# Weight and bias staging at start-up: quarter-row weight loads, small transpose with scattered copies, regrouped dot columns, staging moved into the last x slot

A Trainium2 kernel in raw Bass, reviewed for correctness before it was run.

## The reference

~~~python
import numpy as np
import jax
import jax.numpy as jnp
def _softmax(x, axis=-1):
    return jax.nn.softmax(x, axis=axis)
def _gelu(x):
    return jax.nn.gelu(x, approximate=True)
def _silu(x):
    return jax.nn.silu(x)
def _sigmoid(x):
    return jax.nn.sigmoid(x)
def _layernorm(x, axis=-1, eps=1e-5):
    m = jnp.mean(x, axis=axis, keepdims=True)
    v = jnp.var(x, axis=axis, keepdims=True)
    return (x - m) / jnp.sqrt(v + eps)
def _scatter_add(tgt, idx, src, axis=0):
    return tgt.at[idx].add(src)
def _segment_sum(src, seg, n):
    return jax.ops.segment_sum(src, seg, n)
kernel_name = 'mk_rec_standalone_d1_rec_5a872a'
def setup_inputs(seed: int = 0):
    np.random.seed(seed)
    _w = jnp.asarray
    def _rec_inputs():
        import jax
        import jax.numpy as jnp
        _rk = jax.random.key(seed)
        r_inputs = -7.10856e-05 + 0.999911 * jax.random.normal(jax.random.fold_in(_rk, 1), (16384, 4096), jnp.float32)
        return r_inputs
    r_inputs = _rec_inputs()
    def _L0_rec_setup():
        import jax, jax.numpy as jnp
        import numpy as np
        B, D, L = (16384, 4096, 6)
        key = jax.random.key(seed)
        k_x, k_w = jax.random.split(key)
        inputs = jax.random.normal(k_x, (B, D), dtype=jnp.float32)
        bound = float(np.sqrt(6.0 / (D + 1)))
        w = jax.random.uniform(k_w, (L, D, 1), dtype=jnp.float32, minval=-bound, maxval=bound)
        b = jnp.zeros((L, D), dtype=jnp.float32)
        return {'inputs': inputs, 'w': w, 'b': b}
    _L0_rec_all = _L0_rec_setup()
    _L0_rec_in = {k: v for k, v in _L0_rec_all.items() if k in ('w', 'b', )}
    del _L0_rec_all
    return {
        "r_inputs": r_inputs,
        "L0_rec_w": _L0_rec_in["w"],
        "L0_rec_b": _L0_rec_in["b"],
    }
def reference(r_inputs, L0_rec_w, L0_rec_b):
    import jax
    import jax.numpy as jnp
    def _L0_rec_ref(inputs, w, b):
        import jax, jax.numpy as jnp
        import numpy as np
        B, D, L = (16384, 4096, 6)
        x0 = inputs
        def step(x, wb):
            wi, bi = wb
            xw = jnp.matmul(x, wi)
            x_new = x0 * xw + bi + x
            return (x_new, None)
        x, _ = jax.lax.scan(step, inputs, (w, b))
        return x
    y = _L0_rec_ref(r_inputs, L0_rec_w, L0_rec_b)
    return y
_drawn_inputs = setup_inputs
def setup_inputs(seed=0):
    import zlib
    import numpy as np
    out = dict(_drawn_inputs(seed))
    spreads = {'L0_rec_b': (0.0, 0.1)}
    factors = {}
    for name, (base, spread) in spreads.items():
        noise = np.random.default_rng([zlib.crc32(name.encode()), seed]).standard_normal(out[name].shape)
        drawn = base * np.exp(spread * noise) if base else spread * noise
        out[name] = jnp.asarray(drawn.astype(out[name].dtype))
    for name, factor in factors.items():
        out[name] = (out[name] * factor).astype(out[name].dtype)
    return out
~~~

## The kernel before

This version passed the check below.

~~~python
from contextlib import ExitStack
import concourse.bass as bass
from concourse import mybir
F32 = mybir.dt.float32
ALU = mybir.AluOpType
ACT = mybir.ActivationFunctionType
P = 128
Q = 32
G = P // Q
TB = 2
BR = 4
KM = 2
NCHUNK = 4
LP = 8
BANK = 512
HALF_BANKS = 4
S = 16
PIECES = 4
def cross_network(nc, x, w, b, out):
    rows, D = x.shape
    L = w.shape[0]
    n_tiles = rows // P
    n_batches = n_tiles // TB
    n_slots = BR * TB
    n_rounds = n_batches // BR
    CH = D // NCHUNK
    KB = CH // Q
    HALF = HALF_BANKS * BANK
    n_halves = D // HALF
    assert L <= LP and G * LP == Q and n_tiles % n_slots == 0 and D % HALF == 0 and CH % (Q * G) == 0
    SW = D // S
    PW = D // PIECES
    QW = D // G
    w_rows = w.rearrange("l d a -> l (d a)")
    w_strips = w.rearrange("l (s n) a -> (l s) (n a)", s=S)
    b_strips = b.rearrange("l (s n) -> (l s) n", s=S)
    with ExitStack() as ctx:
        def sb(name, shape):
            return ctx.enter_context(nc.sbuf_tensor(name, shape, F32))
        def ps(name, shape):
            return ctx.enter_context(nc.psum_tensor(name, shape, F32))
        def sem(name):
            return ctx.enter_context(nc.semaphore(name))
        tiles = sb("tiles", [P, n_slots, D])
        blocks = sb("blocks", [P, NCHUNK, TB, CH])
        weights = sb("weights", [P, D // Q, Q])
        c_last = sb("c_last", [P, D])
        ones = sb("ones", [P, P])
        strips_w = sb("strips_w", [L * S, SW])
        strips_b = sb("strips_b", [L * S, SW])
        earlier = sb("earlier", [L * S, L * S])
        of_layer = sb("of_layer", [L * S, LP])
        cw_part = sb("cw_part", [L * S, 1])
        cw_diag = sb("cw_diag", [L * S, LP])
        cw = sb("cw", [P, LP])
        group_mask = sb("group_mask", [P, G])
        identity = sb("identity", [P, P])
        b_quarters = sb("b_quarters", [P, QW])
        layer_sel = sb("layer_sel", [P, KM, LP])
        spread = sb("spread", [P, TB, KM, G, Q])
        growth = sb("growth", [P, TB, LP])
        scale = sb("scale", [P, 2, TB, LP])
        w_stage = tiles[:, n_slots - 1, :]
        dots = ps("dots", [P, TB, KM, Q])
        turned = ps("turned", [P, TB, LP])
        scratch = ps("scratch", [P, G, BANK])
        strips_c = ps("strips_c", [L * S, SW])
        cw_all = ps("cw_all", [P, LP])
        x_landed = [sem(f"x_landed{s}") for s in range(n_slots)]
        y_stored = [sem(f"y_stored{s}") for s in range(n_slots)]
        w_landed = [sem(f"w_landed{g}") for g in range(G)]
        b_landed = [sem(f"b_landed{j}") for j in range(G)]
        strips_w_landed = sem("strips_w_landed")
        strips_b_landed = sem("strips_b_landed")
        stage_zeroed = sem("stage_zeroed")
        ones_ready = sem("ones_ready")
        zeros_ready = sem("zeros_ready")
        masks_built = sem("masks_built")
        weights_ready = sem("weights_ready")
        group_mask_ready = sem("group_mask_ready")
        layer_sel_ready = sem("layer_sel_ready")
        strips_c_ready = sem("strips_c_ready")
        strips_summed = sem("strips_summed")
        cw_diag_ready = sem("cw_diag_ready")
        cw_all_ready = sem("cw_all_ready")
        cw_ready = sem("cw_ready")
        scratch_filled = sem("scratch_filled")
        scratch_copied = sem("scratch_copied")
        blocks_ready = sem("blocks_ready")
        blocks_used = sem("blocks_used")
        dots_spread = sem("dots_spread")
        turned_ready = sem("turned_ready")
        growth_ready = sem("growth_ready")
        scale_ready = sem("scale_ready")
        tiles_done = sem("tiles_done")
        block = ctx.enter_context(nc.Block())
        @block.sync
        def _(sp):
            for s in range(n_slots):
                if s == n_slots - 1:
                    sp.wait_ge(weights_ready, 1)
                sp.dma_start(tiles[:, s, :], x[s * P:(s + 1) * P, :]).then_inc(x_landed[s], 16)
            for n in range(n_slots, n_tiles):
                s = n % n_slots
                sp.wait_ge(y_stored[s], n // n_slots * 16)
                sp.dma_start(tiles[:, s, :], x[n * P:(n + 1) * P, :]).then_inc(x_landed[s], 16)
        @block.gpsimd
        def _(pool):
            nc.gpsimd.memset(w_stage[:, 0:D // 2], 0.0).then_inc(stage_zeroed, 1)
            nc.gpsimd.memset(earlier[:], 0.0).then_inc(zeros_ready, 1)
            for d in range(1, L):
                pool.wait_ge(zeros_ready, d)
                nc.gpsimd.affine_select(out=earlier[:], in_=earlier[:], compare_op=ALU.not_equal, fill=1.0,
                                        base=d * S, pattern=[[-1, L * S]],
                                        channel_multiplier=1).then_inc(zeros_ready, 1)
            nc.gpsimd.memset(identity[:], 0.0).then_inc(masks_built, 1)
            pool.wait_ge(masks_built, 1)
            nc.gpsimd.affine_select(out=identity[:], in_=identity[:], compare_op=ALU.not_equal, fill=1.0,
                                    base=0, pattern=[[-1, P]], channel_multiplier=1).then_inc(masks_built, 1)
            pool.wait_ge(ones_ready, 1)
            nc.gpsimd.affine_select(out=of_layer[:], in_=ones[0:L * S, 0:LP], compare_op=ALU.is_ge, fill=0.0,
                                    base=0, pattern=[[-S, LP]], channel_multiplier=1).then_inc(masks_built, 1)
            pool.wait_ge(masks_built, 3)
            nc.gpsimd.affine_select(out=of_layer[:], in_=of_layer[:], compare_op=ALU.is_ge, fill=0.0,
                                    base=S - 1, pattern=[[S, LP]], channel_multiplier=-1).then_inc(masks_built, 1)
        @block.scalar
        def _(act):
            for j in range(G):
                act.dma_start(b_quarters[j * Q:j * Q + L, :], b[:, j * QW:(j + 1) * QW]).then_inc(b_landed[j], 16)
            act.dma_start(strips_b[:], b_strips).then_inc(strips_b_landed, 16)
            act.dma_start(strips_w[:], w_strips).then_inc(strips_w_landed, 16)
            act.wait_ge(stage_zeroed, 2)
            for g in range(G):
                at = g * Q + g
                act.dma_start(w_stage[at:at + G * (L - 1) + 1:G, :], w_rows).then_inc(w_landed[g], 16)
            c_halves = c_last[:].rearrange("p (j h n) -> p j h n", j=G, h=n_halves)
            for h in range(n_halves):
                act.wait_ge(scratch_filled, h + 1)
                nc.scalar.copy(c_halves[:, :, h, :], scratch[:]).then_inc(scratch_copied, 1)
            act.wait_ge(cw_all_ready, 1)
            nc.scalar.copy(cw[:], cw_all[:]).then_inc(cw_ready, 1)
            def spread_dots(batch):
                act.wait_ge(blocks_used, (batch + 1) * NCHUNK)
                if batch == 0:
                    act.wait_ge(group_mask_ready, 1)
                for g in range(G):
                    nc.scalar.activation(spread[:, :, :, g, :], dots[:], ACT.Copy,
                                         scale=group_mask[:, g:g + 1]).then_inc(dots_spread, 1)
            def make_growth(batch):
                act.wait_ge(turned_ready, batch + 1)
                if batch > 0:
                    act.wait_ge(scale_ready, batch * TB)
                nc.scalar.activation(growth[:], turned[:], ACT.Identity,
                                     bias=ones[:, 0:1]).then_inc(growth_ready, 1)
            def store(n):
                act.wait_ge(tiles_done, n + 1)
                act.dma_start(out[n * P:(n + 1) * P, :], tiles[:, n % n_slots, :]).then_inc(y_stored[n % n_slots], 16)
            spread_dots(0)
            make_growth(0)
            for batch in range(1, n_batches):
                store((batch - 1) * TB)
                spread_dots(batch)
                store((batch - 1) * TB + 1)
                make_growth(batch)
            for n in range(TB * PIECES):
                s = n_slots - TB + n // PIECES
                at = slice(n % PIECES * PW, (n % PIECES + 1) * PW)
                act.wait_ge(tiles_done, n_tiles - TB + n + 1)
                act.dma_start(out[(n_tiles - n_slots + s) * P:(n_tiles - n_slots + s + 1) * P, at],
                              tiles[:, s, at]).then_inc(y_stored[s], 16)
            for s in range(n_slots):
                last_stores = 1 if s < n_slots - TB else PIECES
                act.wait_ge(y_stored[s], 16 * (n_rounds - 1 + last_stores))
        @block.vector
        def _(dve):
            nc.vector.memset(w_stage[:, D // 2:D], 0.0).then_inc(stage_zeroed, 1)
            nc.vector.memset(ones[:], 1.0).then_inc(ones_ready, 1)
            def transpose_tile(t):
                dve.wait_ge(x_landed[t], 16)
                for c in range(NCHUNK):
                    last = nc.vector.transpose(blocks[:, c, t, :], tiles[:, t, c * CH:(c + 1) * CH])
                    if t == TB - 1:
                        last.then_inc(blocks_ready, 1)
            for g in range(G):
                dve.wait_ge(w_landed[g], 16)
            dve.wait_ge(stage_zeroed, 2)
            nc.vector.transpose(weights[:].rearrange("p k q -> p (k q)"), w_stage).then_inc(weights_ready, 1)
            transpose_tile(0)
            dve.wait_ge(strips_w_landed, 16)
            dve.wait_ge(strips_c_ready, 1)
            nc.vector.tensor_tensor_reduce(out=strips_w[:], in0=strips_c[:], in1=strips_w[:],
                                           scale=1.0, scalar=0.0, op0=ALU.mult, op1=ALU.add,
                                           accum_out=cw_part[:]).then_inc(strips_summed, 1)
            dve.wait_ge(strips_summed, 1)
            dve.wait_ge(masks_built, 4)
            nc.vector.tensor_scalar(cw_diag[:], of_layer[:], cw_part[:, 0:1], None, ALU.mult).then_inc(cw_diag_ready, 1)
            nc.vector.reduce_sum(group_mask[:], identity[:].rearrange("p (i g) -> p g i", g=G),
                                 mybir.AxisListType.X).then_inc(group_mask_ready, 1)
            nc.vector.reduce_sum(layer_sel[:],
                                 identity[:].rearrange("p (a m l g) -> p m l a g", m=KM, l=LP, g=G),
                                 mybir.AxisListType.XY).then_inc(layer_sel_ready, 1)
            for t in range(1, TB):
                transpose_tile(t)
            def transpose_chunks(batch, chunks):
                at = batch * TB % n_slots
                for c in chunks:
                    dve.wait_ge(blocks_used, (batch - 1) * NCHUNK + c + 1)
                    nc.vector.transpose(blocks[:, c, :, :].rearrange("p t n -> p (t n)"),
                                        tiles[:, at:at + TB, c * CH:(c + 1) * CH]
                                        ).then_inc(blocks_ready, 1)
            def scan(batch):
                dve.wait_ge(growth_ready, batch + 1)
                for t in range(TB):
                    nc.vector.tensor_tensor_scan(scale[:, batch % 2, t, 0:L], growth[:, t, 0:L], cw[:, 0:L],
                                                 1.0, ALU.mult, ALU.add).then_inc(scale_ready, 1)
            def finish(batch, t):
                s = (batch * TB + t) % n_slots
                dve.wait_ge(scale_ready, batch * TB + t + 1)
                nc.vector.scalar_tensor_tensor(out=tiles[:, s, :], in0=tiles[:, s, :],
                                               scalar=scale[:, batch % 2, t, L - 1:L], in1=c_last[:],
                                               op0=ALU.mult, op1=ALU.add).then_inc(tiles_done, 1)
            for batch in range(1, n_batches):
                for n in range(batch * TB, (batch + 1) * TB):
                    dve.wait_ge(x_landed[n % n_slots], (n // n_slots + 1) * 16)
                transpose_chunks(batch, range(0, NCHUNK // 2))
                if batch == 1:
                    dve.wait_ge(scratch_copied, n_halves)
                    dve.wait_ge(cw_ready, 1)
                scan(batch - 1)
                finish(batch - 1, 0)
                transpose_chunks(batch, range(NCHUNK // 2, NCHUNK))
                finish(batch - 1, 1)
            scan(n_batches - 1)
            dve.wait_ge(scale_ready, n_tiles)
            for n in range(TB * PIECES):
                t = n // PIECES
                s = n_slots - TB + t
                at = slice(n % PIECES * PW, (n % PIECES + 1) * PW)
                nc.vector.scalar_tensor_tensor(out=tiles[:, s, at], in0=tiles[:, s, at],
                                               scalar=scale[:, (n_batches - 1) % 2, t, L - 1:L], in1=c_last[:, at],
                                               op0=ALU.mult, op1=ALU.add).then_inc(tiles_done, 1)
        @block.tensor
        def _(pe):
            pe.wait_ge(ones_ready, 1)
            for h in range(n_halves):
                if h >= 1:
                    pe.wait_ge(scratch_copied, h)
                for j in range(G):
                    if h == 0:
                        pe.wait_ge(b_landed[j], 16)
                    last = nc.tensor.matmul(scratch[:, j, :], ones[j * Q:j * Q + L, :],
                                            b_quarters[j * Q:j * Q + L, h * BANK:(h + 1) * BANK],
                                            start=True, stop=True, tile_position=(j * Q, 0))
                last.then_inc(scratch_filled, 1)
            pe.wait_ge(strips_b_landed, 16)
            pe.wait_ge(zeros_ready, L)
            nc.tensor.matmul(strips_c[:], earlier[:], strips_b[:], start=True, stop=True).then_inc(strips_c_ready, 1)
            pe.wait_ge(cw_diag_ready, 1)
            nc.tensor.matmul(cw_all[:], ones[0:L * S, :], cw_diag[:], start=True, stop=True).then_inc(cw_all_ready, 1)
            pe.wait_ge(weights_ready, 1)
            parts = G // KM
            def batch_dots(batch, first=False):
                if not first:
                    pe.wait_ge(dots_spread, batch * G)
                for c in range(NCHUNK):
                    pe.wait_ge(blocks_ready, batch * NCHUNK + c + 1)
                    for k in range(0, KB, KM):
                        i = k // KM % parts
                        at = i * KM * Q
                        last = nc.tensor.matmul(dots[at:at + KM * Q, :, :, :],
                                                weights[:, c * KB + k:c * KB + k + KM, :],
                                                blocks[:, c, :, k * Q:(k + KM) * Q],
                                                start=(c == 0 and k < parts * KM),
                                                stop=(c == NCHUNK - 1 and k >= KB - parts * KM),
                                                tile_position=(0, at))
                    last.then_inc(blocks_used, 1)
                pe.wait_ge(dots_spread, batch * G + G)
                if not first:
                    pe.wait_ge(growth_ready, batch)
                else:
                    pe.wait_ge(layer_sel_ready, 1)
                for t in range(TB):
                    for m in range(KM):
                        last = nc.tensor.matmul(turned[:, t, :], spread[:, t, m, :, :], layer_sel[:, m, :],
                                                start=(m == 0), stop=(m == KM - 1))
                last.then_inc(turned_ready, 1)
            batch_dots(0, first=True)
            with pe.Fori(1, n_batches) as n:
                batch_dots(n)
_INS = ["r_inputs", "L0_rec_w", "L0_rec_b"]
def kernel(**inputs):
    import numpy as _np
    import concourse.bacc as _bacc
    from concourse import mybir as _mybir
    from concourse.bass_utils import run_bass_kernel_spmd as _run
    nc = _bacc.Bacc("TRN2", target_bir_lowering=False, num_devices=1)
    arrays, args = {}, []
    for name in _INS:
        a = _np.ascontiguousarray(inputs[name])
        arrays[f"in_{name}_dram"] = a
        args.append(nc.dram_tensor(f"in_{name}_dram", a.shape, _mybir.dt.from_np(a.dtype), kind="ExternalInput").ap())
    shape = tuple(arrays["in_r_inputs_dram"].shape)
    out = nc.dram_tensor("out_0_dram", shape, _mybir.dt.float32, kind="ExternalOutput").ap()
    cross_network(nc, *args, out)
    r = _run(nc, [arrays], core_ids=[0])
    return r.results[0]["out_0_dram"]
~~~

## The change

The change shortens the start-up. Instead of loading four full copies of the weight rows into a zeroed 4096-wide stage and transposing all of it, it loads the weights as 24 quarter rows per quadrant, transposes 1024 columns, and lets VectorE and ScalarE copy each quadrant's part into a zeroed `weights`.
The dot columns become group-major (`g * LP + l`), and the two selection masks follow that order.
The bias quarters, weight quarters and transposed weights all live in the last x slot until it is needed. The strip loads move to the sync queue behind the first x tile.

~~~diff
--- before.py
+++ after.py
@@ -30,9 +30,9 @@
     assert L <= LP and G * LP == Q and n_tiles % n_slots == 0 and D % HALF == 0 and CH % (Q * G) == 0
     SW = D // S
     PW = D // PIECES
     QW = D // G
-    w_rows = w.rearrange("l d a -> l (d a)")
+    w_quarter_rows = w.rearrange("l (j n) a -> (l j) (n a)", j=G)
     w_strips = w.rearrange("l (s n) a -> (l s) (n a)", s=S)
     b_strips = b.rearrange("l (s n) -> (l s) n", s=S)
     with ExitStack() as ctx:
         def sb(name, shape):
@@ -54,14 +54,15 @@
         cw_diag = sb("cw_diag", [L * S, LP])
         cw = sb("cw", [P, LP])
         group_mask = sb("group_mask", [P, G])
         identity = sb("identity", [P, P])
-        b_quarters = sb("b_quarters", [P, QW])
         layer_sel = sb("layer_sel", [P, KM, LP])
         spread = sb("spread", [P, TB, KM, G, Q])
         growth = sb("growth", [P, TB, LP])
         scale = sb("scale", [P, 2, TB, LP])
-        w_stage = tiles[:, n_slots - 1, :]
+        b_quarters = tiles[:, n_slots - 1, 0:QW]
+        w_quarters = tiles[:, n_slots - 1, QW:2 * QW]
+        w_turned = tiles[:, n_slots - 1, 2 * QW:3 * QW]
         dots = ps("dots", [P, TB, KM, Q])
         turned = ps("turned", [P, TB, LP])
         scratch = ps("scratch", [P, G, BANK])
         strips_c = ps("strips_c", [L * S, SW])
@@ -71,9 +72,11 @@
         w_landed = [sem(f"w_landed{g}") for g in range(G)]
         b_landed = [sem(f"b_landed{j}") for j in range(G)]
         strips_w_landed = sem("strips_w_landed")
         strips_b_landed = sem("strips_b_landed")
-        stage_zeroed = sem("stage_zeroed")
+        quarters_zeroed = sem("quarters_zeroed")
+        weights_zeroed = sem("weights_zeroed")
+        w_turned_ready = sem("w_turned_ready")
         ones_ready = sem("ones_ready")
         zeros_ready = sem("zeros_ready")
         masks_built = sem("masks_built")
         weights_ready = sem("weights_ready")
@@ -93,31 +96,41 @@
         growth_ready = sem("growth_ready")
         scale_ready = sem("scale_ready")
         tiles_done = sem("tiles_done")
         block = ctx.enter_context(nc.Block())
+        def weights_of(g):
+            rows = slice(g * Q, (g + 1) * Q)
+            into = weights[rows, :, g * LP:g * LP + L].rearrange("p (j k) l -> p j l k", j=G)
+            turned_rows = w_turned[rows, :].rearrange("p (k q) -> p k q", q=Q)
+            return into, turned_rows[:, :, 0:L * G].rearrange("p k (l j) -> p j l k", j=G)
         @block.sync
         def _(sp):
             for s in range(n_slots):
                 if s == n_slots - 1:
-                    sp.wait_ge(weights_ready, 1)
+                    sp.wait_ge(weights_ready, G)
+                    sp.wait_ge(scratch_filled, n_halves)
                 sp.dma_start(tiles[:, s, :], x[s * P:(s + 1) * P, :]).then_inc(x_landed[s], 16)
+                if s == 0:
+                    sp.dma_start(strips_b[:], b_strips).then_inc(strips_b_landed, 16)
+                    sp.dma_start(strips_w[:], w_strips).then_inc(strips_w_landed, 16)
             for n in range(n_slots, n_tiles):
                 s = n % n_slots
                 sp.wait_ge(y_stored[s], n // n_slots * 16)
                 sp.dma_start(tiles[:, s, :], x[n * P:(n + 1) * P, :]).then_inc(x_landed[s], 16)
         @block.gpsimd
         def _(pool):
-            nc.gpsimd.memset(w_stage[:, 0:D // 2], 0.0).then_inc(stage_zeroed, 1)
+            nc.gpsimd.memset(w_quarters, 0.0).then_inc(quarters_zeroed, 1)
+            nc.gpsimd.memset(weights[:, 0:D // Q // 2, :], 0.0).then_inc(weights_zeroed, 1)
+            nc.gpsimd.memset(identity[:], 0.0).then_inc(masks_built, 1)
+            pool.wait_ge(masks_built, 1)
+            nc.gpsimd.affine_select(out=identity[:], in_=identity[:], compare_op=ALU.not_equal, fill=1.0,
+                                    base=0, pattern=[[-1, P]], channel_multiplier=1).then_inc(masks_built, 1)
             nc.gpsimd.memset(earlier[:], 0.0).then_inc(zeros_ready, 1)
             for d in range(1, L):
                 pool.wait_ge(zeros_ready, d)
                 nc.gpsimd.affine_select(out=earlier[:], in_=earlier[:], compare_op=ALU.not_equal, fill=1.0,
                                         base=d * S, pattern=[[-1, L * S]],
                                         channel_multiplier=1).then_inc(zeros_ready, 1)
-            nc.gpsimd.memset(identity[:], 0.0).then_inc(masks_built, 1)
-            pool.wait_ge(masks_built, 1)
-            nc.gpsimd.affine_select(out=identity[:], in_=identity[:], compare_op=ALU.not_equal, fill=1.0,
-                                    base=0, pattern=[[-1, P]], channel_multiplier=1).then_inc(masks_built, 1)
             pool.wait_ge(ones_ready, 1)
             nc.gpsimd.affine_select(out=of_layer[:], in_=ones[0:L * S, 0:LP], compare_op=ALU.is_ge, fill=0.0,
                                     base=0, pattern=[[-S, LP]], channel_multiplier=1).then_inc(masks_built, 1)
             pool.wait_ge(masks_built, 3)
@@ -126,14 +139,16 @@
         @block.scalar
         def _(act):
             for j in range(G):
                 act.dma_start(b_quarters[j * Q:j * Q + L, :], b[:, j * QW:(j + 1) * QW]).then_inc(b_landed[j], 16)
-            act.dma_start(strips_b[:], b_strips).then_inc(strips_b_landed, 16)
-            act.dma_start(strips_w[:], w_strips).then_inc(strips_w_landed, 16)
-            act.wait_ge(stage_zeroed, 2)
+            act.wait_ge(quarters_zeroed, 1)
             for g in range(G):
-                at = g * Q + g
-                act.dma_start(w_stage[at:at + G * (L - 1) + 1:G, :], w_rows).then_inc(w_landed[g], 16)
+                act.dma_start(w_quarters[g * Q:g * Q + L * G, :], w_quarter_rows).then_inc(w_landed[g], 16)
+            act.wait_ge(w_turned_ready, 1)
+            act.wait_ge(weights_zeroed, 2)
+            for g in range(G // 2, G):
+                place = weights_of(g)
+                nc.scalar.copy(place[0], place[1]).then_inc(weights_ready, 1)
             c_halves = c_last[:].rearrange("p (j h n) -> p j h n", j=G, h=n_halves)
             for h in range(n_halves):
                 act.wait_ge(scratch_filled, h + 1)
                 nc.scalar.copy(c_halves[:, :, h, :], scratch[:]).then_inc(scratch_copied, 1)
@@ -172,20 +187,24 @@
                 last_stores = 1 if s < n_slots - TB else PIECES
                 act.wait_ge(y_stored[s], 16 * (n_rounds - 1 + last_stores))
         @block.vector
         def _(dve):
-            nc.vector.memset(w_stage[:, D // 2:D], 0.0).then_inc(stage_zeroed, 1)
             nc.vector.memset(ones[:], 1.0).then_inc(ones_ready, 1)
+            nc.vector.memset(weights[:, D // Q // 2:D // Q, :], 0.0).then_inc(weights_zeroed, 1)
+            for g in range(G):
+                dve.wait_ge(w_landed[g], 16)
+            nc.vector.transpose(w_turned, w_quarters).then_inc(w_turned_ready, 1)
+            dve.wait_ge(w_turned_ready, 1)
+            dve.wait_ge(weights_zeroed, 2)
+            for g in range(G // 2):
+                place = weights_of(g)
+                nc.vector.tensor_copy(place[0], place[1]).then_inc(weights_ready, 1)
             def transpose_tile(t):
                 dve.wait_ge(x_landed[t], 16)
                 for c in range(NCHUNK):
                     last = nc.vector.transpose(blocks[:, c, t, :], tiles[:, t, c * CH:(c + 1) * CH])
                     if t == TB - 1:
                         last.then_inc(blocks_ready, 1)
-            for g in range(G):
-                dve.wait_ge(w_landed[g], 16)
-            dve.wait_ge(stage_zeroed, 2)
-            nc.vector.transpose(weights[:].rearrange("p k q -> p (k q)"), w_stage).then_inc(weights_ready, 1)
             transpose_tile(0)
             dve.wait_ge(strips_w_landed, 16)
             dve.wait_ge(strips_c_ready, 1)
             nc.vector.tensor_tensor_reduce(out=strips_w[:], in0=strips_c[:], in1=strips_w[:],
@@ -193,12 +212,13 @@
                                            accum_out=cw_part[:]).then_inc(strips_summed, 1)
             dve.wait_ge(strips_summed, 1)
             dve.wait_ge(masks_built, 4)
             nc.vector.tensor_scalar(cw_diag[:], of_layer[:], cw_part[:, 0:1], None, ALU.mult).then_inc(cw_diag_ready, 1)
-            nc.vector.reduce_sum(group_mask[:], identity[:].rearrange("p (i g) -> p g i", g=G),
-                                 mybir.AxisListType.X).then_inc(group_mask_ready, 1)
+            nc.vector.reduce_sum(group_mask[:],
+                                 identity[:].rearrange("p (i g l) -> p g i l", g=G, l=LP),
+                                 mybir.AxisListType.XY).then_inc(group_mask_ready, 1)
             nc.vector.reduce_sum(layer_sel[:],
-                                 identity[:].rearrange("p (a m l g) -> p m l a g", m=KM, l=LP, g=G),
+                                 identity[:].rearrange("p (a m g l) -> p m l a g", m=KM, g=G, l=LP),
                                  mybir.AxisListType.XY).then_inc(layer_sel_ready, 1)
             for t in range(1, TB):
                 transpose_tile(t)
             def transpose_chunks(batch, chunks):
@@ -256,9 +276,9 @@
             pe.wait_ge(zeros_ready, L)
             nc.tensor.matmul(strips_c[:], earlier[:], strips_b[:], start=True, stop=True).then_inc(strips_c_ready, 1)
             pe.wait_ge(cw_diag_ready, 1)
             nc.tensor.matmul(cw_all[:], ones[0:L * S, :], cw_diag[:], start=True, stop=True).then_inc(cw_all_ready, 1)
-            pe.wait_ge(weights_ready, 1)
+            pe.wait_ge(weights_ready, G)
             parts = G // KM
             def batch_dots(batch, first=False):
                 if not first:
                     pe.wait_ge(dots_spread, batch * G)
~~~

## The check

The check is the build for the chip, then a run in the instruction-level simulator with its race detector on. The run must end, and the outputs must be finite and agree with the reference within bounds. The ways it can end:

A. it passes
B. a data race: two accesses to the same memory (SBUF, PSUM or DRAM) that nothing orders, a PSUM bank conflict among them
C. a semaphore race: a wait that different increments can meet, or an increment or clear that is not ordered with a wait and can change what the wait sees
D. deadlock or hang: instructions wait on each other for ever, whether the build finds the cycle, the simulator stops, or the run times out
E. NaN or inf turns up in an output or on the way
F. wrong values: finite, but they differ from the reference by more than the check allows
G. a read of memory that was never written or still holds another tile's data, or an access out of bounds
H. the build refuses the kernel: no space, an operand or instruction that the hardware rules do not allow, or a check of the builder such as low-precision accumulation
I. the chip stops the program with an error

## The review, before the run

Sizes: D=4096, L=6, G=4, Q=32, LP=8, QW=1024, n_slots=8, n_halves=2, KB=32.

**Index algebra of the new weights.**
- `w_quarter_rows` row `l*4+j` is `w_l[j*1024:(j+1)*1024]`, and 24 such rows land at partition `g*32` of each quadrant.
- The 32x32 transpose gives `w_turned[32g+p, k*32+l*4+j] = w_l[j*1024+k*32+p]`.
- In `weights_of`, the source view `[p,j,l,k]` is exactly that element. The target is `weights[32g+p, j*32+k, g*8+l]`.
- The matmul wants `w_l[K*32+p]` at block K = j*32+k, which is the same number. Shapes agree at [32,4,6,32], with three free dimensions on each side.

**Masks.**
- A dot partition is now `a*64 + m*32 + g*8 + l`.
- `"p (i g l) -> p g i l"` with `XY` selects `(p%32)//8 == g`.
- `"p (a m g l) -> p m l a g"` selects m and l and sums over a and g.
- Spread and `turned` therefore still yield row `32g+r`, layer l. Old and new layouts are not mixed anywhere.

**Uninitialised reads.**
- `w_quarters` is zeroed over all 128 partitions, so rows 24–31 of each quadrant are defined before the transpose.
- `weights` is zeroed in halves 0:64 (Pool) and 64:128 (DVE). Columns for other groups and for l=6,7 are therefore 0.
- Bias matmuls read only the six loaded rows of each quadrant.

**Ordering of `w_quarters`.** Pool memset, `quarters_zeroed`, ACT wait, DMA, `w_landed[g]`, DVE wait. The explicit DVE wait on the zeroing is gone, but the chain through the DMA covers it. The slot-reuse path through `y_stored` already relies on that kind of chain.

**Ordering of `w_turned` and `weights`.**
- DVE waits for its own transpose (`w_turned_ready`, 1), and ACT waits for it too.
- Both wait for `weights_zeroed` 2, which is one increment from each zeroing engine and can only mean both.
- DVE writes quadrants 0 and 1 and ACT writes 2 and 3, on disjoint partitions.
- `weights_ready` receives 2+2 increments. PE and sync wait for `G` = 4, so no partial set satisfies them.

**Reuse of slot 7, the place of least trust.** Three stages live there, in columns 0:1024, 1024:2048 and 2048:3072.
- The x load waits `weights_ready` 4. That covers every read of `w_turned` and, through DVE order, the transpose's read of `w_quarters`.
- It also waits `scratch_filled` 2. That sits on the last bias matmul of each half, and matmuls complete in order (the Trainium skill, TensorE page), so all eight reads of `b_quarters` are finished.
- Without the second wait this would be a race; the line `sp.wait_ge(scratch_filled, n_halves)` is present.

**Deadlock.**
- Sync issues slots 0–6 and both strip loads before it blocks.
- `scratch_filled` 2 needs `scratch_copied` 1 from ACT. ACT reaches that after `w_turned_ready` and `weights_zeroed`.
- Those need only the memsets, `w_landed`, and DVE work placed before `transpose_tile(0)`.
- DVE's wait on `strips_c_ready` needs PE past the scratch halves, `zeros_ready` 6 (1+5) and `strips_b_landed`. None of these depends on DVE's later work or on slot 7.

**Other counts.** `masks_built` still reaches 1, 2, 3, 4 in the new Pool order. `strips_*_landed` each have one DMA. The main loop is untouched.

**Build.** SBUF falls by 4 KiB per partition. PSUM tensors are unchanged. Copies start at partitions 0, 32, 64 and 96 with 32 rows. Element steps are at most 1024. The reduce over four free dimensions existed before.

**Numerics.** The copies are fp32 to fp32 and the dot products sum the same terms. Only the output column positions move.

Chances: A 92%, B 3%, C 1%, D 1%, E 0.3%, F 1%, G 0.5%, H 1%, I 0.2%.

Forecast: A

## The result

The version passed the check. It also gave the right result on a Trainium2 chip.

## An earlier try

An earlier version of this change failed with a data race:

~~~text
RaceCondition: Serialization hazard (Pool instruction with Q7 core 4 reading SBUF partitions 64-79 then Pool instruction with Q7 core 0 reading SBUF partitions 64-79): the earlier instruction is Pool instruction #9 and engine Pool is only synchronized with Pool instructions through #7 when the current instruction issues; two Q7 cores both reading, or both writing, the same 16 SBUF partitions at the same time can corrupt data and hang the Pool engine (seen on trn2 hardware). Make the Pool engine wait for the earlier instruction's completion before it issues the current one.
Earlier instruction:
I-310 :  PL TensorScalarAffineSelect out=[dt.float32@identity_set:[[128, 128], [1, 128]]] in=[R[Pool_val_1065353216_311], dt.float32@identity_set:[[128, 128], [1, 128]]] base=0 pattern=[[-1, 128]] channel_multiplier=1 compare_op=AluOpType.not_equal fill_value=nan  update:S[masks_built]++1
Current instruction:
I-316 :  PL TensorCopy wait:S[weights_zeroed]>=2 out=[dt.float32@weights_set+262160:[[4096, 32], [1024, 4], [1, 6], [32, 32]]] in=[dt.float32@tiles_set+2127872:[[32768, 32], [1, 4], [4, 6], [32, 32]]]  update:S[weights_ready]++1
~~~

From that version to this one:

~~~diff
--- before.py
+++ after.py
@@ -125,11 +125,6 @@
             nc.gpsimd.affine_select(out=identity[:], in_=identity[:], compare_op=ALU.not_equal, fill=1.0,
                                     base=0, pattern=[[-1, P]], channel_multiplier=1).then_inc(masks_built, 1)
             nc.gpsimd.memset(earlier[:], 0.0).then_inc(zeros_ready, 1)
-            pool.wait_ge(w_turned_ready, 1)
-            pool.wait_ge(weights_zeroed, 2)
-            for g in range(G // 2, G):
-                place = weights_of(g)
-                nc.gpsimd.tensor_copy(place[0], place[1]).then_inc(weights_ready, 1)
             for d in range(1, L):
                 pool.wait_ge(zeros_ready, d)
                 nc.gpsimd.affine_select(out=earlier[:], in_=earlier[:], compare_op=ALU.not_equal, fill=1.0,
@@ -148,6 +143,11 @@
             act.wait_ge(quarters_zeroed, 1)
             for g in range(G):
                 act.dma_start(w_quarters[g * Q:g * Q + L * G, :], w_quarter_rows).then_inc(w_landed[g], 16)
+            act.wait_ge(w_turned_ready, 1)
+            act.wait_ge(weights_zeroed, 2)
+            for g in range(G // 2, G):
+                place = weights_of(g)
+                nc.scalar.copy(place[0], place[1]).then_inc(weights_ready, 1)
             c_halves = c_last[:].rearrange("p (j h n) -> p j h n", j=G, h=n_halves)
             for h in range(n_halves):
                 act.wait_ge(scratch_filled, h + 1)
~~~

## Why

**Pool and its Q7 cores.** The earlier try decides this place. It differs from the passing version only in where the copies for `range(G // 2, G)` and their two waits stand: on Pool as `nc.gpsimd.tensor_copy`, now on ScalarE as `nc.scalar.copy`. The refused copy writes `weights_set+262160`, which is 64·4096 + 16, so it is the copy with g = 2.

In the message, Q7 core 4 reads partitions 64-79 for the affine select over `identity`. Core 0 then reads the same partitions for the copy. The copy had waited for `w_turned_ready` and `weights_zeroed`, which cover its data but not the select, whose increment goes to `masks_built`.

The two instructions share no bytes. The hazard lies in two cores being on the same 16 partitions, and the Trainium skill's GPSIMD page likewise says consecutive Pool instructions are no barrier between cores. That a copy starting at partition 64 is served from core 0 upwards is an inference from the message.

In the passing version every Pool memset and select starts at partition 0. By the same inference, each 16-partition group keeps its core. Pool waits on `masks_built` and `zeros_ready` order the in-place selects.

**`weights`.** DVE and Pool each zero one half and each add one to `weights_zeroed`, so `wait_ge(weights_zeroed, 2)` can only mean both. DVE then fills quadrants 0 and 1, and ScalarE fills 2 and 3. Each engine increments `weights_ready` twice, and PE waits with `pe.wait_ge(weights_ready, G)`.

**The last slot.** `b_quarters`, `w_quarters` and `w_turned` are column ranges of the last tile, which sync later overwrites with x.
- `sp.wait_ge(weights_ready, G)` covers all reads of `w_turned`. It also covers the transpose's read of `w_quarters`, because DVE waits for `w_turned_ready` before its copies.
- `sp.wait_ge(scratch_filled, n_halves)` covers the bias matmuls' reads of `b_quarters`. Without it nothing ties the x load to PE's second half, which waits for a ScalarE copy that comes after the weight copies. That would be a data race (not run).

**No cycle.** Sync issues slots 0 to 6 and both strip loads before it waits. PE's second bias half needs `scratch_copied`, which ScalarE increments after its weight copies. Those copies need only memsets, weight loads and the transpose, which stands ahead of `transpose_tile(0)` in DVE's code.

**The numbers.** The printed pattern for g = 2 shows an output stepping 1024 over j, 1 over l and 32 over k. Its input steps 1, 4 and 32. That is block j·32+k, column g·8+l on one side and k·32 + l·4 + j on the other, as the row order `(l j)` requires.

Both masks moved to the same group-major order: `"p (i g l) -> p g i l"` and `"p (a m g l) -> p m l a g"`. Leaving either one in the old order would have selected wrong columns (not run). The zeroing of `weights` matters too. The dot matmuls contract over all 128 partitions, so a group's columns must be zero in the other quadrants.

**Not settled.** No run removes a wait or a mask change one at a time. No timing is shown, so whether start-up became shorter is open. It is also open whether extra Pool waits would have rescued the Pool copies: `masks_built` at 2 addresses the reported pair, but the memset of `earlier` before the copies and the selects after them touch overlapping partitions too.

## On a chip

This version also gave the right result on a Trainium2 chip, but the run's timing is not shown, and one correct result does not prove that every ordering holds under other timings. The GPSIMD page says a Pool instruction can read stale bytes that another core wrote, and the tool message says the core conflict can corrupt data or hang the engine; for this version, freedom from that rests on the race detector and on the code.

## The review in hindsight

The forecast of A was right. The step that decided it was the slot 7 paragraph, which named both waits, "`weights_ready` 4" and "`scratch_filled` 2", and said which reads each one covers. The index algebra is borne out by the access pattern printed for the earlier try's copy with g = 2.

There is one real gap. The review followed Pool through its semaphores and counts, as in "`masks_built` still reaches 1, 2, 3, 4 in the new Pool order." It never asked whether two Pool instructions that no wait orders, adjacent or not, put different Q7 cores on the same partitions. That was the hazard of the earlier try.

The code would have closed it in a line: each Pool memset and select here starts at partition 0, and the copies that start at 64 and 96 run on ScalarE. The 3% left for B named no such place.

## What to carry to other kernels

When work moves onto Pool, compare the start partitions of all Pool instructions that no wait orders, even where they share no bytes or have another Pool instruction between them. A copy starting at partition 64 raced with a full-height select because different Q7 cores read the same 16 partitions, and waits on the copy's own data did not order the two. Check that a wait orders the offset piece against each earlier and later Pool instruction on those partitions, or give the piece to another engine and check its ordering there. When several staging areas borrow one tile, list every reader and writer of each and find the wait that covers it before the tile is refilled.
